# A change to a kernel

A Trainium2 kernel in raw Bass. Each change is traced through the code before it is run; then its result is given, and at the end why.

## The inputs

From the reference program:

~~~python
kernel_name = 'mk_vit_tower_cls_d1_tok_img256_r4_5b6f8b'
~~~

The reference program's inputs, by name, type and shape:

~~~text
x: float32 [64, 1, 112, 112]
cls_tok: float32 [1, 1, 64]
L0_tok_W: float32 [7, 64]
L0_tok_b: float32 [64]
L0_attn_qkv_w: float32 [192, 64]
L0_attn_qkv_b: float32 [192]
L0_attn_proj_w: float32 [64, 64]
L0_attn_proj_b: float32 [64]
L0_attn_logit_scale: float32 [8]
L0_attn_mlp1_w: float32 [96, 2]
L0_attn_mlp1_b: float32 [96]
L0_attn_mlp2_w: float32 [8, 96]
L0_attn_mlp2_b: float32 [8]
L0_ffn_Wq_pk: float32 [64, 512]
L0_ffn_pk_keys: float32 [2, 64, 8, 32]
L0_ffn_Wq: float32 [64, 512]
L0_ffn_keys_table: float32 [32768, 64]
L0_ffn_values_table: float32 [32768, 64]
L0_ffn_Wo: float32 [512, 64]
~~~

## The kernel

This version passes the check below. Parts that the changes do not touch are left out, as marked.

~~~python
from contextlib import ExitStack
import numpy as np
import concourse.bass as bass
from concourse import mybir
F32 = mybir.dt.float32
F32R = mybir.dt.float32r
U32 = mybir.dt.uint32
ALU = mybir.AluOpType
ACT = mybir.ActivationFunctionType
AX = mybir.AxisListType
B, IMG, C = 64, 112, 64
GRID = 8
L = GRID * GRID + 1
H, HD = 8, 8
META = 96
NK, DK, TOPK = 64, 32, 16
NB = B
CH = NK * NK // 128
HK = NK // 2
QUADS = HK // 4
ORDER = [0, 2, 1, 3]
PASSES = [5, 7, 7, 7, 7, 7, 7, 7, 5, 5]
FIRST = [sum(PASSES[:p]) for p in range(len(PASSES))]
NMAX = max(PASSES)
TP = NMAX * L + 1
TILES = [-(-n * L // 128) for n in PASSES]
TILE = [2 * -(-n * L // (2 * t)) for n, t in zip(PASSES, TILES)]
HEADS = H * len(PASSES)
UNITS = HEADS * CH
PICKED = 128
# ... lines 31 to 37 stand in the diff
    return KEPT if sparse(k) else PASSES[k // H] * L
def tiles(k):
    return -(-KEPT // 128) if sparse(k) else TILES[k // H]
# ... lines 41 to 43 left out
NA, ACC, TK, AT, FR = 3, 3, 5, 6, 7
# ... lines 45 to 47 left out
RANK_BASE = [sum((b - a) * w for a, b, w in RANKS[:i]) for i in range(len(RANKS) + 1)]
NCAND = RANK_BASE[-1]
# ... lines 50 to 57 left out
SCR = 4
TILE_START = {CH * (k - 1) - 16 + 8 * (t + sparse(k)): (k, t) for k in range(HEADS) for t in range(tiles(k))}
PICK_START = {CH * (k - 1) - 16: j for j, k in enumerate(PICKS)}
OUT, BEST, CAND, TOP, SHIFT, ZSUM, HIGH, ZINV, LOW, TURN, TURNED = 1, (2, 3, 5), 6, 8, 13, 14, 15, 16, 16, 18, 19
ROWS = 22
MAPS, TOK, LN1 = ROWS + 3, ROWS + 6, ROWS + 10
# ... lines 64 to 71 stand in the diff
    return TILE_START.get(g - step)
def pick_at(g, step):
    return PICK_START.get(g - step)
# ... lines 75 to 86 left out
    return None
def task_at(p, q, step):
    period = 4 if p == 0 else PERIOD
# ... lines 90 to 96 stand in the diff
        x = (np.arange(GRID) + 0.5) * scale - 0.5
        w = np.maximum(0.0, 1.0 - np.abs(x[:, None] - np.arange(n)[None, :]) / scale)
        return w / w.sum(axis=1, keepdims=True)
# ... lines 100 to 118 left out
    return {
# ... lines 120 to 126 left out
        "iota": np.tile(np.arange(NCAND), (128, 1)),
    }
def build(nc, d):
    with ExitStack() as ctx:
        def sb(name, shape, dt=F32):
            return ctx.enter_context(nc.sbuf_tensor(name, shape, dt))
        def sem(name):
            return ctx.enter_context(nc.semaphore(name))
        consts_in, spread_in = sem("consts_in"), sem("spread_in")
        tables_in = [sem(f"table{h}_in") for h in range(H)]
        set_mm, set_act, set_dve, set_pool = sem("set_mm"), sem("set_act"), sem("set_dve"), sem("set_pool")
        bias_put, bias_in = sem("bias_put"), sem("bias_in")
        fold_turned, fold_copied, fold_mm, fold_out = (
            sem("fold_turned"), sem("fold_copied"), sem("fold_mm"), sem("fold_out"))
        image_in = sem("image_in")
        rows_mm, rows_out, maps_mm, maps_out = sem("rows_mm"), sem("rows_out"), sem("maps_mm"), sem("maps_out")
        tok_mm, cls_set, h1_ready = sem("tok_mm"), sem("cls_set"), sem("h1_ready")
        cen_mm, sq_ready, cen_out, var_mm = sem("cen_mm"), sem("sq_ready"), sem("cen_out"), sem("var_mm")
        std_ready, inv_ready, inv_mm, ln_ready = sem("std_ready"), sem("inv_ready"), sem("inv_mm"), sem("ln_ready")
        qk_mm, qk_out, qk_sq, v_mm, v_out = sem("qk_mm"), sem("qk_out"), sem("qk_sq"), sem("v_mm"), sem("v_out")
# ... lines 147 to 153 stand in the diff
        top_ready, pool_link, shift_ready, sc_shifted = (
            sem("top_ready"), sem("pool_link"), sem("shift_ready"), sem("sc_shifted"))
        z_ready, rz_ready, rz_put, rz_in = sem("z_ready"), sem("rz_ready"), sem("rz_put"), sem("rz_in")
        hi_ready, lo_ready, st_mm, st_ready, st_copied = (
            sem("hi_ready"), sem("lo_ready"), sem("st_mm"), sem("st_ready"), sem("st_copied"))
        a_ready, e_ready, w_ready, out_done, kv_ready = (
            sem("a_ready"), sem("e_ready"), sem("w_ready"), sem("out_done"), sem("kv_ready"))
        x_mm, x_out, x_best, x_cand, x_index, x_where = (
# ... lines 162 to 170 stand in the diff
        s2_sum, s2_inv, p2_ready, pt2_mm, pt2_out = (
            sem("s2_sum"), sem("s2_inv"), sem("p2_ready"), sem("pt2_mm"), sem("pt2_out"))
        v2_mm, v2_out, o2_mm, ffn_added = sem("v2_mm"), sem("v2_out"), sem("o2_mm"), sem("ffn_added")
        y_mm, y_out, y_stored = sem("y_mm"), sem("y_out"), sem("y_stored")
# ... lines 175 to 177 left out
        ident = sb("ident", [128, 128])
# ... lines 179 to 185 left out
        b_v, w_proj = sb("b_v", [L, C]), sb("w_proj", [128, 128])
# ... lines 187 to 206 left out
        y_sb, v2 = s2, sb("v2", [L, NMAX * C + 1])
        sc = sb("sc", [128, SCR, 2 * NK])
        best = sb("best", [128, 2, 2, TOPK])
        rest = sb("rest", [128, 2, NK])
        cand, cand_rest = sb("cand", [128, NCAND]), sb("cand_rest", [128, NCAND])
        top = sb("top", [128, SCR, 24])
        stat = sb("stat", [128, SCR, 4])
        cand_e = sb("cand_e", [128, TOPK])
        iota = sb("iota", [128, NCAND])
# ... lines 216 to 241 stand in the diff
        ps = ctx.enter_context(nc.psum_tensor("ps", [128, 8, 512], F32))
        def bank(stage, p):
            return {"scores": 0, "weights": FR, "output": 1}[stage] if p == 0 else FR
        def tokens(p):
            return PASSES[p] * L
        def of_image(ap, b):
            return ap[:, b * L:(b + 1) * L]
        def by_image(ap, n):
            return ap.rearrange("p (b m) -> p b m", b=n)
# ... lines 251 to 264 left out
        def _(sp):
            def load_image(p):
                if p >= 1:
                    sp.wait_ge(ln_ready, 2 * p)
                sp.dma_start(image[:, 0:PASSES[p], :], x_v[:, FIRST[p]:FIRST[p] + PASSES[p], :]).then_inc(image_in, 16)
            def load_table(h):
                for x, (a, b) in enumerate([(0, 0), (0, 1), (1, 1), (1, 0)]):
                    for o in range(4):
                        first, c = NK * (o % 2) + HK * b, 16 * a + 8 * (o // 2)
# ... lines 274 to 277 left out
            def put_folded(i):
# ... lines 279 to 281 left out
                for x, (a, b) in enumerate([(0, 0), (0, 1), (1, 1), (1, 0)]):
                    for o in range(4):
                        first = HK * a + 16 * (o // 2) + o % 2
# ... lines 285 to 287 left out
            def bring_rz(k):
# ... lines 289 to 297 left out
                sp.dma_start(rz_row[:, 0:tt * nt], rz_dram[k % 2:k % 2 + 1, 0:tt * nt]
                             .to_broadcast([128, tt * nt])).then_inc(rz_in, 16)
# ... lines 300 to 318 left out
            for h in range(H - 2):
                load_table(h)
                if h == 0:
                    sp.wait_ge(set_act, 4)
                    sp.dma_start(bias_dram.rearrange("(l x) -> l x", l=L)[:, 0:BIAS_PITCH]
                                 .rearrange("l (h j) -> h l j", h=H),
                                 bias_row[:, :].unsqueeze(1).to_broadcast([H, L, 2 * L - 1])).then_inc(bias_put, 16)
                if h == 1:
                    sp.wait_ge(bias_put, 16)
# ... lines 328 to 347 left out
            sp.wait_ge(y_stored, 16 * len(PASSES))
            for i in range(len(SPARSE)):
                sp.wait_ge(folded_put[i], 16 * 16)
        @block.gpsimd
        def _(pool):
            P = nc.gpsimd
            P.memset(eps[:, :], EPS).then_inc(set_pool, 1)
            P.memset(xh[:, :], 0.0).then_inc(set_pool, 1)
            P.memset(hx[:, :], 0.0).then_inc(set_pool, 1)
            P.memset(kx[:, :], 0.0).then_inc(set_pool, 1)
# ... lines 358 to 375 stand in the diff
                if q == NRM + 4:
                    pool.wait_ge(nrm_inv, p + 1)
                    P.tensor_copy(inv[:, 0:n, :].rearrange("p b (h d) -> p b h d", d=HD),
                                  by_image(nrm[:, 0:n * 2 * H], n).unsqueeze(3).to_broadcast([L, n, 2 * H, HD]))\
                        .then_inc(nrm_spread, 1)
                j = task_at(p, q, -2)
                if j is not None:
# ... lines 383 to 394 stand in the diff
                pool.wait_ge(best_ready, 6 * (n + 1))
                if n >= 1:
                    pool.wait_ge(top_ready, 5 * (n - 1) + 2)
                b0, b1 = best[0:tt, n % 2, 0, :], best[0:tt, n % 2, 1, :]
                for i, (a, b, w) in enumerate(RANKS):
                    last = P.tensor_tensor(cand[0:tt, RANK_BASE[i]:RANK_BASE[i + 1]].rearrange("p (a b) -> p a b", b=w),
                                           b0[:, a:b].unsqueeze(2).to_broadcast([tt, b - a, w]),
                                           b1[:, 0:w].unsqueeze(1).to_broadcast([tt, b - a, w]), ALU.add)
# ... lines 403 to 424 left out
            def attend(a, u):
                n = PASSES[a // H]
                s = by_image(s2[:, 0:n * L], n)
                if u == 6:
                    pool.wait_ge(s2_red, a + 1)
                    P.tensor_tensor(s, s, red2[:, 0, 0:n].unsqueeze(2).to_broadcast([L, n, L]), ALU.subtract)\
                        .then_inc(s2_sub, 1)
                if u == 11:
                    pool.wait_ge(s2_inv, a + 1)
                    P.tensor_tensor(s, s, red2[:, 1, 0:n].unsqueeze(2).to_broadcast([L, n, L]), ALU.mult)\
                        .then_inc(p2_ready, 1)
            def pick(g):
                j = pick_at(g, X_CAND)
# ... lines 438 to 444 stand in the diff
                                               x_b[:, 1, 0:w].unsqueeze(1).to_broadcast([128, b - a, w]), ALU.add)
                    last.then_inc(x_cand, 1)
# ... lines 447 to 452 stand in the diff
                                               x_if[:, 1, 0:w].unsqueeze(1).to_broadcast([128, b - a, w]), ALU.add)
                    last.then_inc(x_where, 1)
                j = pick_at(g, X_NEG)
                if j is not None:
# ... lines 457 to 475 stand in the diff
                    low_parts(TILE_BASE[h] + t, tile_rows(h))
                if tile_at(g, CAND):
                    h, t = tile_at(g, CAND)
# ... lines 479 to 488 left out
        def _(pe):
            mm = nc.tensor.matmul
            tr = nc.tensor.transpose
            pe.wait_ge(consts_in, CONSTS)
            mm(ps[0:META, 0, 0:2 * L - 1], mlp1, rel, start=True, stop=True).then_inc(set_mm, 1)
            for g in range(2 * H):
                last = mm(ps[0:C, 2 + g // 8, (g % 8) * NK:(g % 8 + 1) * NK], pk_q[:, g, :], pk_k[:, g, :],
                          start=True, stop=True)
            last.then_inc(set_mm, 1)
            for h in range(H):
                last = tr(ps[0:C, 1, h * C:(h + 1) * C], w_q2[:, h * C:(h + 1) * C], ident[0:C, 0:C])
            last.then_inc(set_mm, 1)
            pe.wait_ge(set_act, 1)
# ... lines 502 to 508 stand in the diff
                    if n == 0:
                        pe.wait_ge(h1_ready, p + 1)
                        pe.wait_ge(cls_set, p + 1)
                    else:
                        pe.wait_ge(h2_ready, p + 1)
                    mm(ps[0:128, FR, 0:t], center[:, :], hx[:, 0:t], start=True, stop=True).then_inc(cen_mm, 1)
# ... lines 515 to 525 left out
            def front(p, q):
                alone, n, t, base = p == 0, PASSES[p], tokens(p), H * p
# ... lines 528 to 547 left out
                if q == QK:
                    pe.wait_ge(ln_ready, 2 * p + 1)
                    mm(ps[0:128, FR, 0:t], w_qk[:, :], hx[:, 0:t], start=True, stop=True).then_inc(qk_mm, 1)
# ... lines 551 to 555 left out
                if q == NRM:
                    pe.wait_ge(v_out, p + 1)
# ... lines 558 to 568 left out
                if j is not None:
                    pe.wait_ge(kx_ready, base + j + 1)
                    if j >= 1:
                        pe.wait_ge(s_add if alone else o_out, base + j)
                    for b in range(n):
                        last = mm(of_image(ps[0:L, bank("scores", p), :], b), of_image(qk, b),
                                  of_image(kx, b), start=True, stop=True)
                    last.then_inc(s_mm, 1)
                j = task_at(p, q, 8)
                if j is not None:
                    pe.wait_ge(s_exp, base + j + 1)
# ... lines 580 to 586 stand in the diff
                if j is not None:
                    pe.wait_ge(pt_out, base + j + 1)
# ... lines 589 to 601 stand in the diff
                    mm(ps[0:128, FR, 0:t], w_proj[:, :], hx[:, 0:t], start=True, stop=True).then_inc(proj_mm, 1)
                layernorm(p, q, 1, after_tasks(p) + 6)
            def fold(q):
                g = fold_at(q, 0)
                if g is not None:
# ... lines 607 to 623 left out
            def scores(g, k, t):
                p, tt, n = k // H, tile_rows(k), TILE_BASE[k] + t
                pe.wait_ge(x_out, picked(g, 0))
                pe.wait_ge(x_moved, picked(g, X_TURN))
# ... lines 628 to 637 left out
            def turn_scores(g, k, t):
                tt, n = tile_rows(k), TILE_BASE[k] + t
                pe.wait_ge(x_out, picked(g, 0))
                pe.wait_ge(x_moved, picked(g, X_TURN))
# ... lines 642 to 649 left out
            def pick(g):
                j = pick_at(g, 0)
                if j is not None:
                    k = PICKS[j]
                    pe.wait_ge(sc_out, scored(g))
                    pe.wait_ge(st_ready, turned(g + 1))
                    pe.wait_ge(x_moved, picked(g, X_TURN))
                    src = hx if k % H < 2 else xh
                    mm(ps[0:128, TK, 256:384], src[:, KEPT:KEPT + PICKED], w_sim[:, k % H, :],
# ... lines 659 to 669 stand in the diff
                    pe.wait_ge(st_ready, TILE_BASE[k + 1])
                if g == FOLD_BANK[0]:
                    pe.wait_ge(fold_copied, GROUPS)
# ... lines 673 to 677 left out
                mm(ps[0:128, g % NA, 0:t], spread[:, q * 128:(q + 1) * 128], st[:, k % 2, ORDER[c // QUADS], 0:t],
# ... lines 679 to 689 left out
            def attend(a, u):
                n = PASSES[a // H]
                if u == 3:
                    pe.wait_ge(kv_ready, a + 1)
                    if sparse(a):
                        pe.wait_ge(x_moved, PICKS.index(a) + 1)
# ... lines 696 to 742 left out
        def _(act):
            A = nc.scalar.activation
# ... lines 745 to 747 left out
            A(hid[0:META, :], ps[0:META, 0, 0:2 * L - 1], ACT.Relu).then_inc(set_act, 1)
            act.wait_ge(set_mm, 2)
            A(w_sim[0:C, :, :].rearrange("p h n -> p (h n)"),
              ps[0:C, 2:4, :].rearrange("p a n -> p (a n)"), ACT.Copy).then_inc(set_act, 1)
            act.wait_ge(set_mm, 3)
# ... lines 753 to 758 stand in the diff
            act.wait_ge(set_pool, 1)
            def layernorm(p, q, n, start):
                t, i = tokens(p), 2 * p + n
                if q == start + 1:
                    act.wait_ge(cen_mm, i + 1)
                    A(sq[:, 0:t], ps[0:128, FR, 0:t], ACT.Square).then_inc(sq_ready, 1)
                if q == start + 5:
                    act.wait_ge(var_mm, i + 1)
                    A(std[:, 0:PASSES[p]], ps[0:L, FR, 0:PASSES[p]], ACT.Sqrt, bias=eps[0:L, 0:1])\
                        .then_inc(std_ready, 1)
            def front(p, q):
                n, t, base = PASSES[p], tokens(p), H * p
                if q == ROWS + 1:
                    act.wait_ge(rows_mm, p + 1)
                    A(rows[:, 0:n * 32], ps[0:IMG, FR, 0:n * 32], ACT.Copy).then_inc(rows_out, 1)
                if q == MAPS + 1:
                    act.wait_ge(maps_mm, p + 1)
                    A(maps[:, 0:n * GRID], ps[0:128, FR, 0:n * GRID], ACT.Copy).then_inc(maps_out, 1)
# ... lines 777 to 788 left out
                if q == QK + 1:
                    act.wait_ge(qk_mm, p + 1)
                    A(qk[:, 0:t], ps[0:128, FR, 0:t], ACT.Identity, bias=b_qk[:, 0:1]).then_inc(qk_out, 1)
                if q == QK + 2:
                    act.wait_ge(qk_out, p + 1)
                    A(sq[:, 0:t], qk[:, 0:t], ACT.Square).then_inc(qk_sq, 1)
                if q == NRM + 1:
                    act.wait_ge(nrm_mm, p + 1)
                    A(nrm[:, 0:n * 2 * H], ps[0:L, FR, 0:n * 2 * H], ACT.Sqrt).then_inc(nrm_ready, 1)
# ... lines 798 to 810 stand in the diff
                layernorm(p, q, 1, after_tasks(p) + 6)
            def fold(q):
                g = fold_at(q, 1)
                if g is not None:
# ... lines 815 to 817 left out
                    A(turned_keys[:, g % 2, :, :].rearrange("p c n -> p (c n)"), ps[0:128, FOLD_BANK[g % 2], :], ACT.Copy)\
                        .then_inc(fold_copied, 1)
            def scores(n, tt):
# ... lines 821 to 823 left out
                A(sc[0:tt, n % SCR, :], ps[0:tt, TK, 0:128], ACT.Copy).then_inc(sc_out, 1)
            def partition_sum(n, tt):
                act.wait_ge(shift_ready, n + 1)
                A(cand_e[0:tt, :], top[0:tt, n % SCR, 0:TOPK], ACT.Exp, bias=stat[0:tt, n % SCR, 1:2],
                  accum_out=stat[0:tt, n % SCR, 2:3]).then_inc(z_ready, 1)
            def high_parts(n, tt):
# ... lines 830 to 832 left out
                A(parts[0:tt, :, 0, :].rearrange("p (k s) m -> p k s m", s=2).bitcast(F32R),
                  sc[0:tt, n % SCR, :].rearrange("p (s k m) -> p k s m", s=2, k=2), ACT.Copy).then_inc(hi_ready, 1)
            def turned_scores(k, t):
# ... lines 836 to 839 left out
                A(st[:, k % 2, 0:4:2, t * tt:(t + 1) * tt],
                  ps[0:128, TK, 0:2 * tt].rearrange("p (x t) -> p x t", x=2), ACT.Copy).then_inc(st_ready, 1)
            def exp_unit(g):
# ... lines 843 to 848 left out
                A(wts[:, g % RING, 0:t], ps[0:128, g % NA, 0:t], ACT.Exp).then_inc(e_ready, 1)
            def attend(a, u):
                n = PASSES[a // H]
                if u == 7:
                    act.wait_ge(v2_mm, a + 1)
                    A(v2[:, 0:n * C], ps[0:L, AT, 0:n * C], ACT.Copy).then_inc(v2_out, 1)
                if u == 8:
                    act.wait_ge(s2_sub, a + 1)
                    A(s2[:, 0:n * L], s2[:, 0:n * L], ACT.Exp).then_inc(s2_exp, 1)
                if u == 14:
                    act.wait_ge(pt2_mm, a + 1)
                    A(pt2[:, 0:n * L], ps[0:L, AT, 0:n * L], ACT.Copy).then_inc(pt2_out, 1)
                if u == 20 and a % H == H - 1:
                    act.wait_ge(y_mm, a // H + 1)
                    A(y_sb[:, 0:n * C], ps[0:L, AT, 0:n * C], ACT.Copy).then_inc(y_out, 1)
            def pick(g):
                j = pick_at(g, X_OUT)
                if j is not None:
                    act.wait_ge(x_mm, j + 1)
                    A(x_sc[:, :], ps[0:128, TK, 256:384], ACT.Copy).then_inc(x_out, 1)
                j = pick_at(g, X_INDEX)
                if j is not None:
# ... lines 871 to 873 left out
                    A(x_if[:, 0, :], x_i[:, 0, :], ACT.Copy, scale=float(NK))
                    A(x_if[:, 1, :], x_i[:, 1, :], ACT.Copy).then_inc(x_index, 1)
                j = pick_at(g, X_WEIGHT)
# ... lines 877 to 899 stand in the diff
                    act.wait_ge(v2_mm, PICKS[j])
                    A(kv[:, KEPT:KEPT + PICKED], ps[0:128, TK, 384:512], ACT.Copy).then_inc(x_moved, 1)
            for g, k, u, p, q in slots():
                if 0 <= g < UNITS:
                    exp_unit(g)
                if tile_at(g, OUT):
                    h, t = tile_at(g, OUT)
                    scores(TILE_BASE[h] + t, tile_rows(h))
# ... lines 908 to 923 left out
        def _(dve):
# ... lines 925 to 927 left out
            dve.wait_ge(spread_in, 16)
            V.tensor_copy(spread[:, :], spread_f).then_inc(set_dve, 1)
            V.tensor_scalar(q_scale[:, :], q_scale[:, :], float(np.log(1.0 / 0.01)), None, ALU.min)\
# ... lines 931 to 937 stand in the diff
                    dve.wait_ge(sq_ready, i + 1)
                    V.tensor_copy(xf[:, 0:t], ps[0:C, FR, 0:t]).then_inc(cen_out, 1)
                if q == start + 6:
                    dve.wait_ge(std_ready, i + 1)
                    V.reciprocal(std[:, 0:PASSES[p]], std[:, 0:PASSES[p]]).then_inc(inv_ready, 1)
                if q == start + 9:
                    dve.wait_ge(inv_mm, i + 1)
                    dve.wait_ge(cen_out, i + 1)
                    V.tensor_tensor(xf[:, 0:t], ps[0:C, FR, 0:t], xf[:, 0:t], ALU.mult).then_inc(ln_ready, 1)
            def front(p, q):
                n, t, base = PASSES[p], tokens(p), H * p
                if q == ROWS:
                    if p >= 1:
                        dve.wait_ge(h_moved, p)
                    V.tensor_copy(hf[:, 0:t].rearrange("p (b n) -> p b n", b=n)[:, :, 0:1],
                                  cls_tok.unsqueeze(1).to_broadcast([C, n, 1])).then_inc(cls_set, 1)
# ... lines 954 to 961 stand in the diff
                        .then_inc(nrm_max, 1)
                if q == NRM + 3:
                    dve.wait_ge(nrm_max, p + 1)
                    V.reciprocal(nrm[:, 0:n * 2 * H], nrm[:, 0:n * 2 * H]).then_inc(nrm_inv, 1)
                if q == NRM + 7:
                    dve.wait_ge(nrm_turned, p + 1)
                    V.scalar_tensor_tensor(out=qk[0:C, 0:t], in0=ps[0:C, FR, 0:t], scalar=q_scale[:, 0:1],
                                           in1=qk[0:C, 0:t], op0=ALU.mult, op1=ALU.mult).then_inc(qk_unit, 1)
                    V.tensor_tensor(xf[:, 0:t], ps[C:128, FR, 0:t], qk[C:128, 0:t], ALU.mult).then_inc(qk_unit, 1)
                j = task_at(p, q, 1)
# ... lines 972 to 1004 stand in the diff
                    dve.wait_ge(proj_mm, p + 1)
                    V.scalar_tensor_tensor(out=hf[:, 0:t], in0=ps[C:128, FR, 0:t], scalar=b_proj,
                                           in1=hf[:, 0:t], op0=ALU.add, op1=ALU.add).then_inc(h2_ready, 1)
                layernorm(p, q, 1, after_tasks(p) + 6)
            def fold(q):
                g = fold_at(q, 4)
                if g is not None:
# ... lines 1012 to 1047 left out
            def invert_sum(k, t):
# ... lines 1049 to 1052 left out
                V.reciprocal(rz[0:tt, k % 2, t:t + 1], stat[0:tt, n % SCR, 2:3]).then_inc(rz_ready, 1)
            def mask_unit(g):
                dve.wait_ge(e_ready, g + 1)
                t = dense(g // CH)
                V.scalar_tensor_tensor(out=wts[:, g % RING, 0:t], in0=ps[0:128, g % NA, 0:t], scalar=0.0,
                                       in1=wts[:, g % RING, 0:t], op0=ALU.is_ge, op1=ALU.mult).then_inc(w_ready, 1)
# ... lines 1059 to 1066 left out
            def attend(a, u):
                n = PASSES[a // H]
                s = by_image(s2[:, 0:n * L], n)
                if u == 4:
# ... lines 1071 to 1073 left out
                    V.tensor_tensor(s, by_image(ps[0:L, AT, 0:n * L], n),
                                    causal[:, :].unsqueeze(1).to_broadcast([L, n, L]), ALU.add).then_inc(s2_add, 1)
                if u == 5:
                    dve.wait_ge(s2_add, a + 1)
                    V.tensor_reduce(red2[:, 0, 0:n], s, AX.X, ALU.max).then_inc(s2_red, 1)
                if u == 9:
                    dve.wait_ge(s2_exp, a + 1)
                    V.tensor_reduce(red2[:, 1, 0:n], s, AX.X, ALU.add).then_inc(s2_sum, 1)
                if u == 10:
                    dve.wait_ge(s2_sum, a + 1)
                    V.reciprocal(red2[:, 1, 0:n], red2[:, 1, 0:n]).then_inc(s2_inv, 1)
                if u == 17:
                    dve.wait_ge(o2_mm, a + 1)
                    if a % H == 0:
                        dve.wait_ge(h_moved, a // H + 1)
# ... lines 1089 to 1127 stand in the diff
                    V.reciprocal(x_stat[:, 2:3], x_stat[:, 1:2]).then_inc(x_zinv, 1)
                for step in reversed(range(5)):
                    j = pick_at(g, X_TOP + step)
                    if j is not None:
# ... lines 1132 to 1136 left out
                        else:
                            dve.wait_ge(x_top, 5 * j + step)
                        if step == 0:
                            V.max(x_t[:, 0:8], x_sum[:, :]).then_inc(x_top, 1)
                        if step == 1:
                            V.match_replace(cand_rest[:, :], x_t[:, 0:8], x_sum[:, :], LOWEST).then_inc(x_top, 1)
                        if step == 2:
                            V.max(x_t[:, 8:16], cand_rest[:, :]).then_inc(x_top, 1)
                        if step == 3:
                            V.max_index(x_p[:, 0:8], x_t[:, 0:8], x_sum[:, :]).then_inc(x_top, 1)
                        if step == 4:
                            V.max_index(x_p[:, 8:16], x_t[:, 8:16], cand_rest[:, :]).then_inc(x_top, 1)
                for step in reversed(range(5)):
                    j = pick_at(g, X_BEST + step)
                    if j is not None:
# ... lines 1152 to 1158 left out
                        for side in range(2):
                            s = x_sc[:, side * NK:(side + 1) * NK]
                            first, second = x_b[:, side, 0:8], x_b[:, side, 8:16]
                            if step == 0:
                                V.max(first, s).then_inc(x_best, 1)
                            if step == 1:
                                V.match_replace(rest[:, side, :], first, s, LOWEST).then_inc(x_best, 1)
                            if step == 2:
                                V.max_index(x_i[:, side, 0:8], first, s).then_inc(x_best, 1)
# ... lines 1168 to 1211 left out
    for m, (row, column) in enumerate([(0, 0), (1, 0), (0, 1), (1, 1), (3, 2), (2, 3), (3, 3)]):
# ... lines 1213 to 1242 left out
~~~

## The check

Each version is built for the chip and then run in the instruction-level simulator with its race detector on. The run must end, and the outputs must be finite and agree with the reference within bounds. A version can fail by a data race, a semaphore race, a deadlock, NaN or inf, wrong values, a read of memory that it has not written, or a refusal by the build. The simulator fills memory that was never written with NaN and refuses most reads of bytes that still belong to an earlier tile.

## Change 1, to the kernel above

~~~diff
--- before.py
+++ after.py
@@ -31,7 +31,9 @@
 SPARSE = (1, 3, 5, 7)
 PICKS = [k for k in range(HEADS) if PASSES[k // H] == NMAX and k % H in SPARSE]
 KEPT = NMAX * L - PICKED
-SLOTS = 4
+BATCH = 4
+BATCHES = TOPK // BATCH
+GAP = 3
 def sparse(k):
     return k in PICKS
 def dense(k):
@@ -64,8 +66,11 @@
 QK, VAL, NRM, ATT = LN1 + 11, LN1 + 14, LN1 + 17, LN1 + 28
 PERIOD = 16
 X_OUT, X_BEST, X_CAND, X_INDEX, X_WHERE, X_TOP = 1, 2, 7, 8, 9, 9
-X_NEG, X_WEIGHT, X_POS, X_ZINV, X_NORM, X_ROW, X_FOUND = 13, 14, 15, 16, 17, 17, 21
-X_GATHER, X_ADD, X_TURN, X_MOVE = 22, 30, 77, 78
+X_NEG, X_WEIGHT, X_POS, X_ZINV, X_NORM, X_ROW, X_FOUND = 13, 14, 15, 16, 17, 17, 20
+X_GATHER, X_SCALE = 22, 30
+X_ADD = X_SCALE + GAP * (BATCH - 1) + 1
+X_TURN = X_ADD + GAP * BATCH * (BATCHES - 1) + 1
+X_MOVE = X_TURN + 1
 GROUPS = CH * H // 4
 FOLD, FOLD_EARLY, FOLD_LATE = ROWS, 45, 211
 def tile_at(g, step):
@@ -90,7 +95,7 @@
     j = (q - ATT - step) // period
     return j if (q - ATT - step) % period == 0 and 0 <= j < H else None
 def after_tasks(p):
-    return ATT + (4 if p == 0 else PERIOD) * (H - 1) + 14
+    return ATT + (4 if p == 0 else PERIOD) * (H - 1) + 15
 def shape_constants():
     def resize(n):
         scale = n / GRID
@@ -147,7 +152,7 @@
         nrm_mm, nrm_ready, nrm_max, nrm_inv = sem("nrm_mm"), sem("nrm_ready"), sem("nrm_max"), sem("nrm_inv")
         nrm_spread, nrm_turned, qk_unit = sem("nrm_spread"), sem("nrm_turned"), sem("qk_unit")
         kx_ready, s_mm, s_add, s_red, s_sub = sem("kx_ready"), sem("s_mm"), sem("s_add"), sem("s_red"), sem("s_sub")
-        s_exp, s_sum, s_inv = sem("s_exp"), sem("s_sum"), sem("s_inv")
+        s_exp, s_inv = sem("s_exp"), sem("s_inv")
         pt_mm, pt_out, o_mm, o_out = sem("pt_mm"), sem("pt_out"), sem("o_mm"), sem("o_out")
         ot_mm, ot_out, proj_mm, h2_ready = sem("ot_mm"), sem("ot_out"), sem("proj_mm"), sem("h2_ready")
         sc_mm, sc_out, best_ready, cand_ready = sem("sc_mm"), sem("sc_out"), sem("best_ready"), sem("cand_ready")
@@ -162,9 +167,9 @@
             sem("x_mm"), sem("x_out"), sem("x_best"), sem("x_cand"), sem("x_index"), sem("x_where"))
         x_top, x_neg, x_weight, x_pos, x_zinv, x_norm = (
             sem("x_top"), sem("x_neg"), sem("x_weight"), sem("x_pos"), sem("x_zinv"), sem("x_norm"))
-        x_row, x_found, x_add, x_turned, x_moved = (
-            sem("x_row"), sem("x_found"), sem("x_add"), sem("x_turned"), sem("x_moved"))
-        x_in = [sem(f"x_in{i}") for i in range(SLOTS)]
+        x_row, x_found, x_scaled, x_add, x_turned, x_moved = (
+            sem("x_row"), sem("x_found"), sem("x_scaled"), sem("x_add"), sem("x_turned"), sem("x_moved"))
+        x_in = [sem(f"x_in{i}") for i in range(2 * BATCH)]
         folded_put = [sem(f"folded_put{h}") for h in SPARSE]
         xh_ready, h_moved = sem("xh_ready"), sem("h_moved")
         s2_mm, s2_add, s2_red, s2_sub, s2_exp = sem("s2_mm"), sem("s2_add"), sem("s2_red"), sem("s2_sub"), sem("s2_exp")
@@ -216,26 +221,35 @@
         x_sc, x_b, x_i = sb("x_sc", [128, 2 * NK]), sb("x_b", [128, 2, TOPK]), sb("x_i", [128, 2, TOPK], U32)
         x_if, x_sum, x_at = sb("x_if", [128, 2, TOPK]), sb("x_sum", [128, NCAND]), sb("x_at", [128, NCAND])
         x_t, x_p, x_pf = sb("x_t", [128, TOPK]), sb("x_p", [128, TOPK], U32), sb("x_pf", [128, TOPK])
-        x_rf, x_r, x_w = sb("x_rf", [128, TOPK]), sb("x_r", [128, TOPK], U32), sb("x_w", [128, TOPK])
+        x_rf, x_r, x_w = sb("x_rf", [128, TOPK]), sb("x_r", [128, 2, TOPK], U32), sb("x_w", [128, 2, TOPK])
+        x_hit = sb("x_hit", [128, BATCH, NCAND])
         x_stat = sb("x_stat", [128, 4])
-        x_rows, x_acc = sb("x_rows", [128, SLOTS, 128]), sb("x_acc", [128, 128])
+        x_rows = sb("x_rows", [128, 2, 1 + BATCH, 128])
+        x_acc = x_rows[:, 0, 0, :]
         folded = [nc.dram_tensor(f"folded{h}", (NK * NK, 128), F32, kind="Internal").ap() for h in SPARSE]
         red2 = sb("red2", [L, 2, NMAX])
         hx = sb("hx", [128, TP])
         xf, hf = hx[0:C, :], hx[C:128, :]
         qk = sb("qk", [128, TP])
-        vf = sb("vf", [L, NMAX, C])
+        vf = sb("vf", [L, NMAX, H, HD + 1])
         scratch = sb("scratch", [128, 4 * TP])
         image = scratch[0:IMG, 0:NMAX * IMG].rearrange("p (b x) -> p b x", b=NMAX)
         rows, maps = scratch[0:IMG, 784:1008], scratch[:, 1008:1064]
         sq = scratch[:, 0:TP]
         inv = scratch[0:L, 0:NMAX * 128].rearrange("p (b c) -> p b c", b=NMAX)
-        expo, pt = (scratch[0:L, 0:2 * TP].rearrange("p (a n) -> p a n", a=2),
-                    scratch[0:L, 2 * TP:4 * TP].rearrange("p (a n) -> p a n", a=2))
+        kx = scratch[:, 3 * TP:4 * TP]
+        def expo(p, j):
+            t, first = PASSES[p] * L, j % 2 * PASSES[p] * L if p == 0 else 0
+            return scratch[0:L, first:first + t]
+        def pt(p):
+            t = PASSES[p] * L
+            first = 2 * t if p == 0 else TP
+            return scratch[0:L, first:first + t]
+        def o_tok(p):
+            return scratch[0:L, 3 * TP - 8 - PASSES[p] * C:3 * TP - 8].rearrange("p (b c) -> p b c", b=PASSES[p])
         turned_keys = wts[:, :, :].rearrange("p r t -> p (r t)")[:, 0:1024].rearrange("p (k c n) -> p k c n", k=2, c=4)
         hid, rel, mlp1 = (wts[0:META + 1, 0, 0:2 * L - 1], wts[0:3, 1, 0:2 * L - 1], wts[0:3, 2, 0:META])
-        kx = sb("kx", [128, TP])
-        nrm, o_tok = scratch[0:L, 1240:1352], sb("o_tok", [L, NMAX, C])
+        nrm = scratch[0:L, 1240:1352]
         bias_row = scratch[0:H, 1360:1360 + 2 * L - 1]
         std = sb("std", [L, NMAX])
         red = sb("red", [L, 2, 2, NMAX])
@@ -358,18 +372,19 @@
             P.memset(s2[:, :], 0.0).then_inc(set_pool, 1)
             P.memset(v2[:, :], 0.0).then_inc(set_pool, 1)
             P.memset(mean[:, :], 1.0 / C).then_inc(set_pool, 1)
-            pool.wait_ge(set_pool, 7)
+            P.memset(vf[:, :, :, :], 1.0).then_inc(set_pool, 1)
+            pool.wait_ge(set_pool, 8)
             P.memset(w_fold[0:C, :, C:128], 0.0).then_inc(set_pool, 1)
             P.memset(center[0:C, :], 0.0).then_inc(set_pool, 1)
             P.memset(w_proj[0:C, 0:C], 0.0).then_inc(set_pool, 1)
-            pool.wait_ge(set_pool, 10)
+            pool.wait_ge(set_pool, 11)
             P.memset(center[C:128, C:128], 0.0).then_inc(set_pool, 1)
             P.memset(w_proj[C:128, :], 0.0).then_inc(set_pool, 1)
             P.memset(w_qk[C:128, :], 0.0).then_inc(set_pool, 1)
             P.memset(w_v[C:128, :], 0.0).then_inc(set_pool, 1)
             P.memset(w_sim[C:128, :, :], 0.0).then_inc(set_pool, 1)
             P.memset(w_fold[C:128, :, 0:C], 0.0).then_inc(set_pool, 1)
-            pool.wait_ge(set_pool, 16)
+            pool.wait_ge(set_pool, 17)
             pool.wait_ge(consts_in, CONSTS)
             def front(p, q):
                 n, t, base = PASSES[p], tokens(p), H * p
@@ -383,12 +398,14 @@
                     pool.wait_ge(qk_unit, 2 * p + 2)
                     if j >= 1:
                         pool.wait_ge(s_mm, base + j)
+                    if base + j == 0:
+                        pool.wait_ge(bias_put, 16)
                     P.tensor_scalar(kx[0:C, 0:t], xf[:, 0:t], head_of[0:C, j:j + 1], None, ALU.mult)\
                         .then_inc(kx_ready, 1)
                 j = task_at(p, q, 3)
                 if j is not None:
                     pool.wait_ge(s_red, base + j + 1)
-                    e = by_image(expo[:, j % 2, 0:t], n)
+                    e = by_image(expo(p, j), n)
                     P.tensor_tensor(e, e, red[:, j % 2, 0, 0:n].unsqueeze(2).to_broadcast([L, n, L]),
                                     ALU.subtract).then_inc(s_sub, 1)
             def candidates(n, tt):
@@ -438,7 +455,7 @@
                 if j is not None:
                     pool.wait_ge(x_best, 10 * j + 8)
                     if j >= 1:
-                        pool.wait_ge(x_row, TOPK * j)
+                        pool.wait_ge(x_top, 5 * j)
                     for i, (a, b, w) in enumerate(RANKS):
                         last = P.tensor_tensor(x_sum[:, RANK_BASE[i]:RANK_BASE[i + 1]].rearrange("p (a b) -> p a b", b=w),
                                                x_b[:, 0, a:b].unsqueeze(2).to_broadcast([128, b - a, w]),
@@ -447,6 +464,8 @@
                 j = pick_at(g, X_WHERE)
                 if j is not None:
                     pool.wait_ge(x_index, j + 1)
+                    if j >= 1:
+                        pool.wait_ge(x_row, 3 * BATCHES * j)
                     for i, (a, b, w) in enumerate(RANKS):
                         last = P.tensor_tensor(x_at[:, RANK_BASE[i]:RANK_BASE[i + 1]].rearrange("p (a b) -> p a b", b=w),
                                                x_if[:, 0, a:b].unsqueeze(2).to_broadcast([128, b - a, w]),
@@ -457,19 +476,19 @@
                     pool.wait_ge(x_top, 5 * j + 1)
                     P.tensor_scalar(x_stat[:, 0:1], x_t[:, 0:1], -1.0, None, ALU.mult).then_inc(x_neg, 1)
                 for r in range(TOPK):
-                    j = pick_at(g, X_GATHER + 3 * r)
+                    j = pick_at(g, X_GATHER + GAP * r)
                     if j is not None:
-                        i = SPARSE.index(PICKS[j] % H)
-                        if r % 4 == 0:
-                            pool.wait_ge(x_found, 4 * j + r // 4 + 1)
+                        i, b = SPARSE.index(PICKS[j] % H), r // BATCH
+                        if r % BATCH == 0:
+                            pool.wait_ge(x_found, BATCHES * j + b + 1)
+                            if BATCHES * j + b >= 2:
+                                pool.wait_ge(x_add, BATCHES * j + b - 1)
                         if r == 0:
                             pool.wait_ge(folded_put[i], 16 * 16)
-                        if TOPK * j + r >= SLOTS:
-                            pool.wait_ge(x_add, TOPK * j + r - SLOTS + 1)
                         nc.gpsimd.indirect_dma_start(
-                            out=x_rows[:, r % SLOTS, :], out_offset=None, in_=folded[i],
-                            in_offset=bass.IndirectOffsetOnAxis(ap=x_r[:, r:r + 1], axis=0))\
-                            .then_inc(x_in[r % SLOTS], 16)
+                            out=x_rows[:, b % 2, 1 + r % BATCH, :], out_offset=None, in_=folded[i],
+                            in_offset=bass.IndirectOffsetOnAxis(ap=x_r[:, j % 2, r:r + 1], axis=0))\
+                            .then_inc(x_in[r % (2 * BATCH)], 16)
             for g, k, u, p, q in slots():
                 if tile_at(g, LOW):
                     h, t = tile_at(g, LOW)
@@ -502,7 +521,7 @@
             pe.wait_ge(set_dve, 1)
             mm(ps[0:H, 4, 0:2 * L - 1], mlp2[:, :], hid[:, :], start=True, stop=True).then_inc(set_mm, 1)
             pe.wait_ge(set_act, 5)
-            pe.wait_ge(set_pool, 16)
+            pe.wait_ge(set_pool, 17)
             def layernorm(p, q, n, start):
                 t, i = tokens(p), 2 * p + n
                 if q == start:
@@ -580,7 +599,7 @@
                     if j >= 1:
                         pe.wait_ge(pt_out, base + j)
                     for b in range(n):
-                        last = tr(of_image(ps[0:L, bank("weights", p), :], b), of_image(expo[:, j % 2, :], b),
+                        last = tr(of_image(ps[0:L, bank("weights", p), :], b), of_image(expo(p, j), b),
                                   ident[0:L, 0:L])
                     last.then_inc(pt_mm, 1)
                 j = task_at(p, q, 11)
@@ -589,13 +608,13 @@
                     if j >= 1:
                         pe.wait_ge(o_out, base + j)
                     for b in range(n):
-                        last = mm(ps[0:L, bank("output", p), b * HD:(b + 1) * HD], of_image(pt[:, j % 2, :], b),
-                                  vf[:, b, j * HD:(j + 1) * HD], start=True, stop=True)
+                        last = mm(ps[0:L, bank("output", p), b * (HD + 1):(b + 1) * (HD + 1)], of_image(pt(p), b),
+                                  vf[:, b, j, :], start=True, stop=True)
                     last.then_inc(o_mm, 1)
                 if q == after_tasks(p):
                     pe.wait_ge(o_out, base + H)
                     for b in range(n):
-                        last = tr(of_image(ps[0:C, FR, :], b), o_tok[:, b, :], ident[0:L, 0:L])
+                        last = tr(of_image(ps[0:C, FR, :], b), o_tok(p)[:, b, :], ident[0:L, 0:L])
                     last.then_inc(ot_mm, 1)
                 if q == after_tasks(p) + 3:
                     pe.wait_ge(ot_out, p + 1)
@@ -659,11 +678,11 @@
                        start=True, stop=True).then_inc(x_mm, 1)
                 j = pick_at(g, X_TURN)
                 if j is not None:
-                    pe.wait_ge(x_add, TOPK * (j + 1))
+                    pe.wait_ge(x_add, BATCHES * (j + 1))
                     pe.wait_ge(sc_out, scored(g))
                     pe.wait_ge(st_ready, turned(g + 1))
                     pe.wait_ge(x_out, picked(g, 0))
-                    tr(ps[0:128, TK, 384:512], x_acc[:, :], ident[:, :]).then_inc(x_turned, 1)
+                    tr(ps[0:128, TK, 384:512], x_acc, ident[:, :]).then_inc(x_turned, 1)
             def spread_scores(g):
                 k, c = g // CH, g % CH
                 if c == 0:
@@ -753,6 +772,7 @@
             A(w_fold[0:C, :, 0:C], ps[0:C, 1, :].rearrange("p (h c) -> p h c", h=H), ACT.Copy, scale=SCALE2)\
                 .then_inc(set_act, 1)
             act.wait_ge(set_mm, 4)
+            act.wait_ge(set_pool, 8)
             A(bias_row[:, :], ps[0:H, 4, 0:2 * L - 1], ACT.Copy).then_inc(set_act, 1)
             act.wait_ge(set_dve, 3)
             A(q_scale[:, :], q_scale[:, :], ACT.Exp).then_inc(set_act, 1)
@@ -798,13 +818,13 @@
                 j = task_at(p, q, 5)
                 if j is not None:
                     act.wait_ge(s_sub, base + j + 1)
-                    A(expo[:, j % 2, 0:t], expo[:, j % 2, 0:t], ACT.Exp).then_inc(s_exp, 1)
+                    A(expo(p, j), expo(p, j), ACT.Exp).then_inc(s_exp, 1)
                 j = task_at(p, q, 9)
                 if j is not None:
                     act.wait_ge(pt_mm, base + j + 1)
-                    if j >= 2:
-                        act.wait_ge(o_mm, base + j - 1)
-                    A(pt[:, j % 2, 0:t], ps[0:L, bank("weights", p), 0:t], ACT.Copy).then_inc(pt_out, 1)
+                    if j >= 1:
+                        act.wait_ge(o_mm, base + j)
+                    A(pt(p), ps[0:L, bank("weights", p), 0:t], ACT.Copy).then_inc(pt_out, 1)
                 if q == after_tasks(p) + 1:
                     act.wait_ge(ot_mm, p + 1)
                     A(xf[:, 0:t], ps[0:C, FR, 0:t], ACT.Copy).then_inc(ot_out, 1)
@@ -877,23 +897,32 @@
                 if j is not None:
                     act.wait_ge(x_neg, j + 1)
                     act.wait_ge(x_top, 5 * j + 3)
-                    if j >= 1:
-                        act.wait_ge(x_add, TOPK * j)
-                    A(x_w[:, :], x_t[:, :], ACT.Exp, bias=x_stat[:, 0:1], accum_out=x_stat[:, 1:2])\
+                    if j >= 2:
+                        act.wait_ge(x_scaled, TOPK * (j - 1))
+                    A(x_w[:, j % 2, :], x_t[:, :], ACT.Exp, bias=x_stat[:, 0:1], accum_out=x_stat[:, 1:2])\
                         .then_inc(x_weight, 1)
                 j = pick_at(g, X_POS)
                 if j is not None:
                     act.wait_ge(x_top, 5 * (j + 1))
                     if j >= 1:
-                        act.wait_ge(x_row, TOPK * j)
+                        act.wait_ge(x_row, 3 * BATCHES * j)
                     A(x_pf[:, :], x_p[:, :], ACT.Copy).then_inc(x_pos, 1)
-                for b in range(4):
-                    j = pick_at(g, X_FOUND + 4 * b)
+                for b in range(BATCHES):
+                    j = pick_at(g, X_FOUND + 3 * b)
                     if j is not None:
-                        act.wait_ge(x_row, TOPK * j + 4 * b + 4)
-                        if j >= 1 and b == 0:
-                            act.wait_ge(x_add, TOPK * j)
-                        A(x_r[:, 4 * b:4 * b + 4], x_rf[:, 4 * b:4 * b + 4], ACT.Copy).then_inc(x_found, 1)
+                        act.wait_ge(x_row, 3 * (BATCHES * j + b + 1))
+                        if j >= 2 and b == 0:
+                            act.wait_ge(x_scaled, TOPK * (j - 1))
+                        A(x_r[:, j % 2, BATCH * b:BATCH * (b + 1)], x_rf[:, BATCH * b:BATCH * (b + 1)], ACT.Copy)\
+                            .then_inc(x_found, 1)
+                for r in range(TOPK):
+                    j = pick_at(g, X_SCALE + GAP * r)
+                    if j is not None:
+                        if r == 0:
+                            act.wait_ge(x_norm, j + 1)
+                        act.wait_ge(x_in[r % (2 * BATCH)], 16 * (TOPK // (2 * BATCH) * j + r // (2 * BATCH) + 1))
+                        row = x_rows[:, r // BATCH % 2, 1 + r % BATCH, :]
+                        A(row, row, ACT.Copy, scale=x_w[:, j % 2, r:r + 1]).then_inc(x_scaled, 1)
                 j = pick_at(g, X_MOVE)
                 if j is not None:
                     act.wait_ge(x_turned, j + 1)
@@ -931,7 +960,7 @@
                 .then_inc(set_dve, 1)
             V.memset(st[:, :, :, :].rearrange("p a x t -> p (a x t)").bitcast(F32), 0.0).then_inc(set_dve, 1)
             dve.wait_ge(set_act, 5)
-            dve.wait_ge(set_pool, 16)
+            dve.wait_ge(set_pool, 17)
             def layernorm(p, q, n, start):
                 t, i = tokens(p), 2 * p + n
                 if q == start + 2:
@@ -954,8 +983,10 @@
                 layernorm(p, q, 0, LN1)
                 if q == VAL + 1:
                     dve.wait_ge(v_mm, p + 1)
-                    V.tensor_tensor(vf[:, 0:n, :], ps[0:L, FR, 0:n * C].rearrange("p (b c) -> p b c", b=n),
-                                    b_v[:, :].unsqueeze(1).to_broadcast([L, n, C]), ALU.add).then_inc(v_out, 1)
+                    V.tensor_tensor(vf[:, 0:n, :, 0:HD],
+                                    ps[0:L, FR, 0:n * C].rearrange("p (b h d) -> p b h d", b=n, h=H),
+                                    b_v[:, :].rearrange("p (h d) -> p h d", h=H).unsqueeze(1)
+                                    .to_broadcast([L, n, H, HD]), ALU.add).then_inc(v_out, 1)
                 if q == NRM + 2:
                     dve.wait_ge(nrm_ready, p + 1)
                     V.tensor_scalar(nrm[:, 0:n * 2 * H], nrm[:, 0:n * 2 * H], 1e-12, None, ALU.max)\
@@ -972,33 +1003,31 @@
                 if j is not None:
                     dve.wait_ge(s_mm, base + j + 1)
                     dve.wait_ge(bias_in, 16)
-                    if j >= 2:
+                    if p == 0 and j >= 2:
                         dve.wait_ge(pt_mm, base + j - 1)
-                    V.tensor_tensor(by_image(expo[:, j % 2, 0:t], n), by_image(ps[0:L, bank("scores", p), 0:t], n),
+                    if p >= 1 and j >= 1:
+                        dve.wait_ge(pt_mm, base + j)
+                    V.tensor_tensor(by_image(expo(p, j), n), by_image(ps[0:L, bank("scores", p), 0:t], n),
                                     pos_bias[:, j, :].unsqueeze(1).to_broadcast([L, n, L]), ALU.add).then_inc(s_add, 1)
                 j = task_at(p, q, 2)
                 if j is not None:
                     dve.wait_ge(s_add, base + j + 1)
-                    V.tensor_reduce(red[:, j % 2, 0, 0:n], by_image(expo[:, j % 2, 0:t], n), AX.X, ALU.max)\
+                    V.tensor_reduce(red[:, j % 2, 0, 0:n], by_image(expo(p, j), n), AX.X, ALU.max)\
                         .then_inc(s_red, 1)
-                j = task_at(p, q, 6)
-                if j is not None:
-                    dve.wait_ge(s_exp, base + j + 1)
+                j = task_at(p, q, 12)
+                if j is not None:
+                    dve.wait_ge(o_mm, base + j + 1)
                     if j >= 2:
                         dve.wait_ge(o_out, base + j - 1)
-                    V.tensor_reduce(red[:, j % 2, 1, 0:n], by_image(expo[:, j % 2, 0:t], n), AX.X, ALU.add)\
-                        .then_inc(s_sum, 1)
-                j = task_at(p, q, 7)
-                if j is not None:
-                    dve.wait_ge(s_sum, base + j + 1)
-                    V.reciprocal(red[:, j % 2, 1, 0:n], red[:, j % 2, 1, 0:n]).then_inc(s_inv, 1)
-                j = task_at(p, q, 12)
-                if j is not None:
-                    dve.wait_ge(o_mm, base + j + 1)
+                    V.reciprocal(red[:, j % 2, 1, 0:n], ps[0:L, bank("output", p), HD:n * (HD + 1):HD + 1])\
+                        .then_inc(s_inv, 1)
+                j = task_at(p, q, 13)
+                if j is not None:
                     dve.wait_ge(s_inv, base + j + 1)
                     if p >= 1:
                         dve.wait_ge(ot_mm, p)
-                    V.tensor_tensor(o_tok[:, 0:n, j * HD:(j + 1) * HD], by_image(ps[0:L, bank("output", p), 0:n * HD], n),
+                    V.tensor_tensor(o_tok(p)[:, :, j * HD:(j + 1) * HD],
+                                    by_image(ps[0:L, bank("output", p), 0:n * (HD + 1)], n)[:, :, 0:HD],
                                     red[:, j % 2, 1, 0:n].unsqueeze(2).to_broadcast([L, n, HD]), ALU.mult)\
                         .then_inc(o_out, 1)
                 if q == after_tasks(p) + 4:
@@ -1089,39 +1118,43 @@
                     V.tensor_tensor(h_sb[:, 0:n * L], ps[0:C, AT, 0:n * L], h_sb[:, 0:n * L], ALU.add)\
                         .then_inc(ffn_added, 1)
             def pick(g):
-                for r in range(TOPK):
-                    j = pick_at(g, X_ADD + 3 * r)
+                for b in range(BATCHES):
+                    j = pick_at(g, X_ADD + GAP * BATCH * b)
                     if j is not None:
-                        if r == 0:
-                            dve.wait_ge(x_norm, j + 1)
-                            if j >= 1:
-                                dve.wait_ge(x_turned, j)
-                        else:
-                            dve.wait_ge(x_add, TOPK * j + r)
-                        dve.wait_ge(x_in[r % SLOTS], 16 * (TOPK // SLOTS * j + r // SLOTS + 1))
-                        row, w = x_rows[:, r % SLOTS, :], x_w[:, r:r + 1]
-                        if r == 0:
-                            V.tensor_scalar(x_acc[:, :], row, w, None, ALU.mult).then_inc(x_add, 1)
-                        else:
-                            V.scalar_tensor_tensor(out=x_acc[:, :], in0=row, scalar=w, in1=x_acc[:, :],
-                                                   op0=ALU.mult, op1=ALU.add).then_inc(x_add, 1)
-                for r in range(TOPK):
-                    j = pick_at(g, X_ROW + r)
+                        dve.wait_ge(x_scaled, TOPK * j + BATCH * (b + 1))
+                        if b >= 1:
+                            dve.wait_ge(x_add, BATCHES * j + b)
+                        if b == 1 and j >= 1:
+                            dve.wait_ge(x_turned, j)
+                        V.tensor_reduce(x_rows[:, 1 - b % 2, 0, :],
+                                        x_rows[:, b % 2, (0 if b else 1):, :].rearrange("p r c -> p c r"),
+                                        AX.X, ALU.add).then_inc(x_add, 1)
+                for step in range(3 * BATCHES):
+                    j = pick_at(g, X_ROW + step)
                     if j is not None:
-                        if r == 0:
+                        b = step // 3
+                        if step == 0:
                             dve.wait_ge(x_pos, j + 1)
                             dve.wait_ge(x_where, j + 1)
                             if j >= 1:
-                                dve.wait_ge(x_found, 4 * j)
+                                dve.wait_ge(x_found, BATCHES * j)
                         else:
-                            dve.wait_ge(x_row, TOPK * j + r)
-                        V.scalar_tensor_tensor(out=x_sum[:, :], in0=iota[:, :], scalar=x_pf[:, r:r + 1], in1=x_at[:, :],
-                                               op0=ALU.is_equal, op1=ALU.mult, accum_out=x_rf[:, r:r + 1])\
-                            .then_inc(x_row, 1)
+                            dve.wait_ge(x_row, 3 * BATCHES * j + step)
+                        shape = [128, BATCH, NCAND]
+                        if step % 3 == 0:
+                            V.tensor_tensor(x_hit[:, :, :], iota[:, :].unsqueeze(1).to_broadcast(shape),
+                                            x_pf[:, BATCH * b:BATCH * (b + 1)].unsqueeze(2).to_broadcast(shape),
+                                            ALU.is_equal).then_inc(x_row, 1)
+                        if step % 3 == 1:
+                            V.tensor_tensor(x_hit[:, :, :], x_hit[:, :, :], x_at[:, :].unsqueeze(1).to_broadcast(shape),
+                                            ALU.mult).then_inc(x_row, 1)
+                        if step % 3 == 2:
+                            V.tensor_reduce(x_rf[:, BATCH * b:BATCH * (b + 1)], x_hit[:, :, :], AX.X, ALU.add)\
+                                .then_inc(x_row, 1)
                 j = pick_at(g, X_NORM)
                 if j is not None:
                     dve.wait_ge(x_zinv, j + 1)
-                    V.tensor_scalar(x_w[:, :], x_w[:, :], x_stat[:, 2:3], None, ALU.mult).then_inc(x_norm, 1)
+                    V.tensor_scalar(x_w[:, j % 2, :], x_w[:, j % 2, :], x_stat[:, 2:3], None, ALU.mult).then_inc(x_norm, 1)
                 j = pick_at(g, X_ZINV)
                 if j is not None:
                     dve.wait_ge(x_weight, j + 1)
~~~

### Trace

1. Inventory, in diff order.
- Constants: `BATCH=4`, `BATCHES=4`, `GAP=3`. `X_FOUND`=20, `X_SCALE`=30, `X_ADD`=30+9+1=40, `X_TURN`=40+36+1=77, `X_MOVE`=78. `after_tasks` grows by one.
- Semaphores: `s_sum` goes, `x_scaled` is new, `x_in` has 8 entries.
- Buffers: `x_r` and `x_w` get two halves. `x_hit` is new. `x_rows` is [128,2,5,128] and `x_acc` is its half 0, row 0. `vf` is [65,7,8,9]. `kx`, `expo`, `pt` and `o_tok` are views of `scratch`.
- Pool: `vf` memset, counts 8/11/17, `bias_put` wait, new waits before `x_sum` and `x_at`, batched gathers.
- PE: count 17, `expo(p, j)`, `pt(p)`, 9-column output, `o_tok(p)`, `x_add` count.
- ACT: `set_pool` 8 before `bias_row`, single `pt`, `x_w`/`x_r` halves, scaling of gathered rows.
- DVE: count 17, `vf` write, sum taken from the output matmul, batched adds, three-step row lookup.

2. Set-up counts. Pool memsets are eps, xh, hx, kx, s2, v2, mean, vf = 8. Three more give 11, six more give 17. PE, DVE and Pool all wait on 17. About 140 semaphores are named, below the 256 on the core, of which some are reserved.

3. Layout of `scratch`: TP = 7*65+1 = 456, 1824 columns. `kx` is 1368..1823 and `bias_row` 1360..1488 on partitions 0-7. `nrm` is 1240..1351, `inv` 0..895, `maps` 1008..1063. For p=0, `expo` is 0..324 and 325..649, `pt` 650..974, `o_tok` 1040..1359. For n=7, `expo` is 0..454, `pt` 456..910, `o_tok` 912..1359. The four attention views are mutually disjoint in each pass.

4. Does `bias_row` collide with `kx`? The memset of `kx` is one of the first eight, and ACT now has `act.wait_ge(set_pool, 8)` before writing. The DMA reads the row, and Pool holds its first `kx` write with `pool.wait_ge(bias_put, 16)`. Full completion of a DMA means its reads are finished. Leftover bias values lie in relative columns 0..120 on partitions 0-7, and the first `kx` write covers 0..324 on 0..63. Partitions 64-127 of `kx` must stay zero: `expo`, `pt` and `o_tok` reach partition 64 but stop at column 1359.

5. Could `o_tok` overwrite live `nrm` or `maps`? `nrm` is last read by Pool for `nrm_spread`; the turn, `nrm_turned`, `qk_unit`, `kx_ready`, `s_mm` chain comes before any `o_out`. `inv` under `expo` and `pt` is read before `nrm_turned`, on which `qk_unit` waits. For the next pass, the image load waits `ln_ready` 2p, after `ot_mm`, and the rows and maps writes follow it through `image_in` and `rows_mm`.

6. Single `expo` for p>=1. Task j's DVE add waits `pt_mm` base+j, so transpose j-1 is complete. At p=0 the two halves keep the base+j-1 wait. ACT writes `pt(p)` after `o_mm` base+j. At p=0 with period 4, task j's `pt` write is at 4j+9 and output j-1 at 4(j-1)+11 = 4j+7, so no circular wait. Output j waits `o_out` of j-1, at 4j+9, before its slot 4j+11.

7. The denominator: matmul j takes `pt` [keys, queries] and `vf[:, b, j, :]`, 9 columns, ninth 1.0 from the memset; `V.tensor_tensor(vf[:, 0:n, :, 0:HD]` never touches it. Column 8 thus holds the sum over keys. The slice `HD:n*(HD+1):HD+1` gives 8,17,...,62 for n=7, seven values. The output spans 63 fp32 columns in one bank. The write to `vf` has three free dimensions per operand; the Trainium skill's scalar-operand page describes the tensor-tensor layout as three 3-D patterns, with partitions carried separately, so it fits.

8. `wait o_mm` was dropped from the multiply. It now waits `s_inv` base+j+1, whose reciprocal waited `o_mm`. The reciprocal for j>=2 waits `o_out` base+j-1, so reader j-2 of that parity is done. For p>=1 bank `FR` is next written by scores j+1 after `o_out` base+j+1. The last multiply is at step 13, and `after_tasks` at step 15 waits `o_out` base+H.

9. Row lookup, steps 17..28. Each `x_row` op waits its predecessor. Batch b's sum is step 19+3b, count 12j+3b+3, and `x_found` at 20+3b waits exactly that. For j=1, step 0 waits `x_found` 4, which covers the last reads of `x_hit` and `x_rf`. `x_pf` and `x_at` rewrites wait `x_row` 12j. `x_sum` now waits `x_top` 5j, and no lookup writes it any more.

10. Gathers. Batch B=4j+b waits `x_add` B-1 for B>=2, so batch B-2 of the same half is summed. B=2: gather at step 46 waits 1, and add 0 is at 40. B=3: step 58 waits 2, add at 52. B=4 (j=1): step 86 of pick 0 waits 3, add at 64. `x_in[r % 8]` is used by r and r+8; the second issue is behind an add that waited the scaling that waited the first. Counts 16, 32, then 48 for j=1, r=0 match `16*(2j + r//8 + 1)`. No two DMAs share a semaphore in flight.

11. Scaling at 30+3r: row 4b+3 at 39+12b, add at 40+12b waits `x_scaled` 16j+4b+4. ACT Copy takes a [128,1] scale; ScalarE accepts scale as a pointer operand. `x_w` and `x_r` of j=2 wait `x_scaled` 16, finishing pick 0. `x_stat[:, 1:2]` for j=1 is rewritten after ACT passed `x_norm` 1.

12. Ping-pong sum. b=0 reads half 0 rows 1-4, writes half 1 row 0; b=1 reads all half 1, writes half 0 row 0; b=2 back; b=3 ends in half 0 row 0 = `x_acc`. Input and output never overlap. b=1 of j>=1 waits `x_turned` j. Is b=0 of j=1 ordered after b=3 of pick 0, which read half 1 row 0? It has no direct `x_add` wait. Pick 0's b=3 is at 76 and PE's turn at 77 waits `x_add` 4. PE's later `a_ready` matmuls sit behind that wait in its queue, and DVE masks wait through `e_ready` for them before step 64+40=104. That orders it.

13. Space. Two removed buffers free 1824+1792 bytes. `x_rows` less old `x_acc` adds 2560, `vf` 224, `x_r`/`x_w` 128, `x_hit` 16*NCAND. Growth is small, and the total cannot be formed.

14. Weighing. No fault survives. The riskiest new access is `kx` over `bias_row`, closed by `pool.wait_ge(bias_put, 16)` and `act.wait_ge(set_pool, 8)`; second is half 1 row 0 across picks, closed by PE's `x_add` wait. Unprinted slot ranges and the remaining space are residual risk. The forecast is a pass.

Verdict before the run: it passes the check (chance of passing: 82 in 100).

### Result

The version passed the check. It also gave the right result on a Trainium2 chip.

## Why change 1 passed

A near version failed with a data race:

~~~text
RaceCondition: Serialization hazard (Pool instruction with Q7 core 4 writing SBUF partitions 64-79 then Pool instruction with Q7 core 0 writing SBUF partitions 64-79): the earlier instruction is Pool instruction #7 and engine Pool is only synchronized with Pool instructions through #4 when the current instruction issues; two Q7 cores both reading, or both writing, the same 16 SBUF partitions at the same time can corrupt data and hang the Pool engine (seen on trn2 hardware). Make the Pool engine wait for the earlier instruction's completion before it issues the current one.
Earlier instruction:
[cut]
~~~

From that version to this one:

~~~diff
--- before.py
+++ after.py
@@ -369,5 +369,5 @@
             P.memset(xh[:, :], 0.0).then_inc(set_pool, 1)
             P.memset(hx[:, :], 0.0).then_inc(set_pool, 1)
-            P.memset(kx[C:128, :], 0.0).then_inc(set_pool, 1)
+            P.memset(kx[:, :], 0.0).then_inc(set_pool, 1)
             P.memset(s2[:, :], 0.0).then_inc(set_pool, 1)
             P.memset(v2[:, :], 0.0).then_inc(set_pool, 1)
@@ -773,4 +773,5 @@
                 .then_inc(set_act, 1)
             act.wait_ge(set_mm, 4)
+            act.wait_ge(set_pool, 8)
             A(bias_row[:, :], ps[0:H, 4, 0:2 * L - 1], ACT.Copy).then_inc(set_act, 1)
             act.wait_ge(set_dve, 3)
~~~

The easiest place to break was the set-up of `kx`, now a slice of `scratch`. The checker's rule, stated in the message, is that two Q7 cores may not write the same 16 partitions at once. Cores are counted from the operand's start partition.

The near version had `P.memset(kx[C:128, :], 0.0)`, so core 0 writes partitions 64-79. A memset from partition 0 puts core 4 there. The likely pair is `P.memset(hx[:, :], 0.0)` and then that memset; the message gives only #7 and the synchronized count #4. No Pool wait stands between those lines.

Here `P.memset(kx[:, :], 0.0)` starts at 0, as do the other printed memsets before `pool.wait_ge(set_pool, 8)`, so core maps match. The memsets that start at C come only after `pool.wait_ge(set_pool, 11)`, when the eight and the three from partition 0 are complete.

The full memset has a price. It also clears partitions 0-7 of columns 1368..1488 of `scratch`, which `bias_row` (1360..1488) shares. `act.wait_ge(set_pool, 8)` orders ACT's write after it, and `pool.wait_ge(bias_put, 16)` holds Pool's first later `kx` write until the DMA has read the row. Without the ACT wait, no printed wait would order the memset before the copy (not run).

The trace in hindsight. Steps 3 and 4 decided it: they found the overlap of `kx` with `bias_row` and both waits that close it. The trace missed the other half of the cause: no step checks which Q7 core each set-up memset uses, and step 2 only counts them. Step 12 closes `x_rows` half 1 through PE matmuls, `a_ready` and `e_ready`; the increment of `a_ready` on PE and ACT's wait for it are left out. A printed route is shorter: ACT at step 78 waits `act.wait_ge(x_turned, j + 1)` before it scales pick 1's first row at 64+30=94. The run settles the space sum left open in step 13 and the slot ranges doubted in step 14. The stated result on a Trainium2 chip was right too.

To carry over. When a buffer cleared by a Pool memset moves into shared scratch, check the memset's start partition against its unwaited Pool neighbours, and order the whole cleared range against every other engine that writes the new overlap.
